# A change to a kernel

A Trainium2 kernel in raw Bass. Each change is traced through the code before it is run; then its result is given, and at the end why.

## The inputs

From the reference program:

~~~python
kernel_name = 'mk_macaron_d1_jaxref_r8_33ab12'
_drawn_inputs = setup_inputs
def setup_inputs(seed: int=0):
    np.random.seed(seed)
    _w = jnp.asarray
    def _L0_attn_setup():
        import jax, jax.numpy as jnp
        import numpy as np
        B, N, D = (4, 512, 128)
        EPS = 1e-05
        key = jax.random.key(seed)
        kx, kq, kk, kv, ka, kg, ko = jax.random.split(key, 7)
        s = D ** (-0.5)
        return {'x': jax.random.normal(kx, (B, N, D), dtype=jnp.float32), 'gamma': jnp.ones((D,), dtype=jnp.float32), 'wq': jax.random.normal(kq, (D, D), dtype=jnp.float32) * s, 'wk': jax.random.normal(kk, (D, D), dtype=jnp.float32) * s, 'wv': jax.random.normal(kv, (D, D), dtype=jnp.float32) * s, 'wa': jax.random.normal(ka, (D, 2 * D), dtype=jnp.float32) * s, 'wg': jax.random.normal(kg, (D, D), dtype=jnp.float32) * s, 'wo': jax.random.normal(ko, (D, D), dtype=jnp.float32) * s}
    _L0_attn_in = _L0_attn_setup()
    def _L0_ffn_setup():
        import jax, jax.numpy as jnp
        import numpy as np
        BLOCK = 16
        _GRID = jnp.array([0.0, 0.5, 1.0, 1.5, 2.0, 3.0, 4.0, 6.0], dtype=jnp.float32)
        _MID = jnp.array([0.25, 0.75, 1.25, 1.75, 2.5, 3.5, 5.0], dtype=jnp.float32)
        def fp4_quant_dequant(x):
            shape = x.shape
            xb = x.reshape(shape[:-1] + (shape[-1] // BLOCK, BLOCK))
            scale = jnp.max(jnp.abs(xb), axis=-1, keepdims=True) / 6.0
            scale = jnp.maximum(scale, jnp.float32(1e-12))
            xn = xb / scale
            idx = jnp.searchsorted(_MID, jnp.abs(xn))
            q = _GRID[idx] * jnp.sign(xn) * scale
            return q.reshape(shape)
        def fp4_linear(x, w):
            xq = fp4_quant_dequant(x)
            wq = fp4_quant_dequant(w)
            return jnp.einsum('bsk,nk->bsn', xq, wq)
        key = jax.random.key(seed)
        k1, k2, k3, k4 = jax.random.split(key, 4)
        H, I = (128, 352)
        x = jax.random.normal(k1, (4, 512, H), dtype=jnp.float32)
        w_gate = jax.random.normal(k2, (I, H), dtype=jnp.float32) * 0.02
        w_up = jax.random.normal(k3, (I, H), dtype=jnp.float32) * 0.02
        w_down = jax.random.normal(k4, (H, I), dtype=jnp.float32) * 0.02
        return {'x': x, 'w_gate': w_gate, 'w_up': w_up, 'w_down': w_down}
    _L0_ffn_in = _L0_ffn_setup()
    _d = {'L0_attn_x': _L0_attn_in['x'], 'L0_attn_gamma': _L0_attn_in['gamma'], 'L0_attn_wq': _L0_attn_in['wq'], 'L0_attn_wk': _L0_attn_in['wk'], 'L0_attn_wv': _L0_attn_in['wv'], 'L0_attn_wa': _L0_attn_in['wa'], 'L0_attn_wg': _L0_attn_in['wg'], 'L0_attn_wo': _L0_attn_in['wo'], 'L0_ffn_w_gate': _L0_ffn_in['w_gate'], 'L0_ffn_w_up': _L0_ffn_in['w_up'], 'L0_ffn_w_down': _L0_ffn_in['w_down']}
    _x0 = _d['L0_attn_x']
    _d['L0_attn_x'] = jax.random.normal(jax.random.fold_in(jax.random.key(seed), 1), (8, 256, 128), dtype=_x0.dtype)
    del _x0
    return _d
def setup_inputs(seed=0):
    import zlib
    import numpy as np
    out = dict(_drawn_inputs(seed))
    spreads = {'L0_attn_gamma': (1.0, 0.2)}
    factors = {'L0_ffn_w_gate': 4.936, 'L0_ffn_w_up': 4.626, 'L0_ffn_w_down': 4.722}
    for name, (base, spread) in spreads.items():
        noise = np.random.default_rng([zlib.crc32(name.encode()), seed]).standard_normal(out[name].shape)
        drawn = base * np.exp(spread * noise) if base else spread * noise
        out[name] = jnp.asarray(drawn.astype(out[name].dtype))
    for name, factor in factors.items():
        out[name] = (out[name] * factor).astype(out[name].dtype)
    return out
~~~

## The kernel

This version passes the check below. Parts that the changes do not touch are left out, as marked.

~~~python
from contextlib import ExitStack
import concourse.bass as bass
import numpy as np
from concourse import mybir
ALU = mybir.AluOpType
ACT = mybir.ActivationFunctionType
AX = mybir.AxisListType
F32 = mybir.dt.float32
BF16 = mybir.dt.bfloat16
I32 = mybir.dt.int32
P = 128
BANK = 512
BLOCK = 16
# ... lines 14 to 18 left out
FOURTH_SCALE = 2 * SQUARE_SCALE
# ... lines 20 to 26 left out
def macaron(nc, x, gamma, wq, wk, wv, wa, wg, wo, w_gate, w_up, w_down, out):
    B, N, D = x.shape
    I = w_gate.shape[0]
    assert D == P and N == 2 * P
    TILES = B * N // P
    PAIRS = TILES // 2
    PD = 2 * D
    PI = 2 * I
    QC = PD + PI
    QB = QC // BLOCK
    CH = [(c, min(P, I - c)) for c in range(0, I, P)]
    NCH = len(CH)
    GU_COLS = 2 * NCH * D
    W_COLS = GU_COLS + I
# ... lines 41 to 52 left out
    with ExitStack() as ctx:
# ... lines 54 to 58 left out
        x_tok = sb("x_tok", [P, TILES, D])
# ... lines 60 to 64 left out
        w_raw = sb("w_raw", [P, W_COLS])
        w_amax = sb("w_amax", [P, W_COLS // BLOCK])
        w_nscale = sb("w_nscale", [P, W_COLS // BLOCK])
        w_inv = sb("w_inv", [P, W_COLS // BLOCK])
        w_sq = sb("w_sq", [P, W_COLS], BF16)
        w_round = sb("w_round", [P, W_COLS])
        gate_T = sb("gate_T", [P, I])
        up_T = sb("up_T", [P, I])
        down_T = sb("down_T", [P, NCH, D])
        gamma_col = sb("gamma_col", [P, 1])
        gamma_s = sb("gamma_s", [P, 1])
        proj_raw = sb("proj_raw", [P, 6, D])
        proj_w = sb("proj_w", [P, 6, D])
        wo_sb = sb("wo_sb", [P, D])
# ... lines 79 to 85 left out
        q_in = sb("q_in", [P, 2, QC])
# ... lines 87 to 93 left out
        xh_T = sb("xh_T", [P, 2, 2, NCH + 1, P])
# ... lines 95 to 116 left out
        down_ps = psum[:, DN, 0:PD].rearrange("p (t d) -> p t d", d=D)
# ... lines 118 to 125 left out
        wd_in = sem("wd_in")
        proj_in = sem("proj_in")
# ... lines 128 to 132 left out
        gamma_ready = sem("gamma_ready")
        proj_ready = sem("proj_ready")
# ... lines 135 to 137 left out
        w_scaled = sem("w_scaled")
        w_inverse = sem("w_inverse")
        w_valued = sem("w_valued")
        w_squared = sem("w_squared")
        w_added = sem("w_added")
        w_rounded = sem("w_rounded")
        w_fp4ed = sem("w_fp4ed")
# ... lines 145 to 153 left out
        norm_ready = sem("norm_ready")
        x_normed = sem("x_normed")
        q_amaxed = sem("q_amaxed")
# ... lines 157 to 236 left out
        last_sq = [psum[:, UP + t, 0:I].bitcast(I32) for t in range(2)]
        LAST_DN = (GATE, TT)
        def last_cols(t):
            return slice(PD + t * I, PD + (t + 1) * I)
        def batch_bank(f, b):
            return TT + (b % 2 if f == 0 else 0)
        def norm_count(f, j):
            return 2 * (j // 2 + 1) + f * 2 * (CHUNKS + PAIRS)
        def blocks(ap):
            return ap.rearrange("p (b k) -> p b k", k=BLOCK)
        def spread(ap, n):
            return ap.unsqueeze(2).to_broadcast([P, n, BLOCK])
        block = ctx.enter_context(nc.Block())
        @block.sync
        def _(sp):
            for n in range(LOADS):
                sp.dma_start(x_tok[:, n * TL:(n + 1) * TL, :], x_v[:, n * TL:(n + 1) * TL, :]).then_inc(x_in[n], 16)
                if n == 0:
# ... lines 255 to 260 stand in the diff
            sp.dma_start(proj_raw[:, 0:2, :], wa.rearrange("k (c n) -> k c n", c=2)).then_inc(proj_in, 16)
            sp.dma_start(wo_sb[:, :], wo).then_inc(proj_in, 16)
            for i in range(LAST):
                sp.wait_ge(ffn_added, pair_of(1, i) + 1)
                sp.dma_start(out_v[:, 2 * i:2 * i + 2, :], x_tok[:, 2 * i:2 * i + 2, :]).then_inc(out_done, 16)
            sp.wait_ge(last_out, 1)
            sp.dma_start(out_v[:, 2 * LAST, :], x_tok[:, 2 * LAST, :]).then_inc(out_done, 16)
            sp.wait_ge(out_done, 16 * (PAIRS + 1))
        @block.tensor
        def _(pe):
            def turn_batch(f, b):
                q, (first, n) = batch(f, b), BATCHES[f][b]
                pe.wait_ge(q_fp4ed, q + 1)
                wait(pe, q_T_ready, q)
                if f > 0:
                    pe.wait_ge(y_ready, 1)
                for k in range(2 * n):
                    mm = nc.tensor.transpose(psum[:, batch_bank(f, b), k * P:(k + 1) * P], q_fp4[:, b % 2, k * D:(k + 1) * D],
                                             ident[:, :])
                mm.then_inc(q_turned, 1)
            def turn(f, s):
# ... lines 282 to 290 left out
                for t in range(2):
                    if f == 0 or carried < 0:
                        nc.tensor.transpose(psum[:, TT + t, NCH * P:(NCH + 1) * P], q_fp4[:, slot, t * D:(t + 1) * D], ident[:, :])
# ... lines 294 to 297 left out
            def x_T(j, t):
                if j < AHEAD:
                    return pre_T[:, j, t * P:(t + 1) * P]
                return xh_T[:, j % 2, t, NCH, :]
            def gate_mm(f, j, t):
                if t == 0:
                    pe.wait_ge(q_T_ready, round_of_x(f, j) + 1)
                    if f > 0 and j == 0:
                        pe.wait_ge(y_ready, 3)
                wait(pe, silu_ready, 2 * pair_of(f, j) + t)
                nc.tensor.matmul(psum[:, GATE, 0:I], x_T(j, t), gate_T[:, :], start=True, stop=True).then_inc(gate_done, 1)
            def up_mm(f, j):
                wait(pe, hid_ready, pair_of(f, j))
                if f > 0 and j == 0:
                    pe.wait_ge(y_ready, 2)
                    pe.wait_ge(attn_added, 3)
                for t in range(2):
                    mm = nc.tensor.matmul(psum[:, UP + t, 0:I], x_T(j, t), up_T[:, :], start=True, stop=True)
                mm.then_inc(up_done, 1)
            def down_mm(f, s):
                pe.wait_ge(q_T_ready, round_of(f, s) + 1)
                wait(pe, ffn_added, pair_of(f, s))
                if f > 0 and s == 0:
                    pe.wait_ge(attn_added, 4)
                for t in range(2):
                    for c, (at, n) in enumerate(CH):
                        mm = nc.tensor.matmul(psum[:, DN, t * D:(t + 1) * D], xh_T[0:n, s % 2, t, c, :], down_T[0:n, c, :],
# ... lines 325 to 331 stand in the diff
                mm.then_inc(w_turned, 1)
            def turn_a(i):
                pe.wait_ge(a_normed, 2 * i + 2)
                wait(pe, a_T_ready, i)
                for t in range(2):
                    at = (2 * i + t) * D
                    mm = nc.tensor.transpose(psum[:, A_XT, t * P:(t + 1) * P], a_norm[:, at:at + D], ident[:, :])
                mm.then_inc(a_turned, 1)
            def project_part(bank, i, weights):
                for half, w in enumerate(weights):
                    mm = nc.tensor.matmul(psum[:, bank[i % 2], half * N:(half + 1) * N], proj_w[:, w, :],
                                          a_T[:, i % AHEAD, :], start=True, stop=True)
                return mm
            def project_ri(i):
                pe.wait_ge(a_T_ready, i + 1)
                if i == 0:
                    pe.wait_ge(proj_ready, 1)
                    pe.wait_ge(silu_ready, 2 * PAIRS)
# ... lines 350 to 375 left out
            def project_out(c):
                pe.wait_ge(y_ready, c + 1)
                for t in range(CHUNK_TILES):
                    at = c * CHUNK + t * P
                    mm = nc.tensor.matmul(psum[:, OUT[c], t * D:(t + 1) * D], y_out[:, at:at + P], wo_sb[:, :],
                                          start=False, stop=True, skip_group_check=True)
                mm.then_inc(attn_out, 1)
            def ffn_step(f, s):
                if s + 3 < PAIRS:
                    up_mm(f, s + 3)
                turn(f, s)
                if s + 3 < PAIRS:
                    gate_mm(f, s + 3, 1)
                down_mm(f, s)
                if s + 4 < PAIRS:
                    gate_mm(f, s + 4, 0)
            def turn_weights(m):
                for c, (at, n) in enumerate(CH):
                    mm = nc.tensor.transpose(psum[:, (GATE, UP)[m], at:at + n],
# ... lines 395 to 414 stand in the diff
            turn_batch(0, 2)
            turn_down_weights()
            gate_mm(0, 2, 0)
            up_mm(0, 2)
            gate_mm(0, 2, 1)
            gate_mm(0, 3, 0)
            pe.wait_ge(w_ready, 4)
            for s in range(PAIRS - 2):
                ffn_step(0, s)
            project(0)
            turn(0, PAIRS - 2)
            project_ri(1)
            project_qk(1)
            turn(0, PAIRS - 1)
            down_mm(0, PAIRS - 2)
            project_vg(1)
            turn_a(4)
# ... lines 432 to 446 left out
            turn_batch(1, 0)
            gate_mm(1, 0, 0)
            up_mm(1, 0)
            gate_mm(1, 0, 1)
            project_x(CHUNKS - 1)
            gate_mm(1, 1, 0)
            gate_mm(1, 1, 1)
            turn_batch(1, 1)
            project_out(CHUNKS - 1)
            gate_mm(1, 2, 0)
            up_mm(1, 1)
            gate_mm(1, 2, 1)
            gate_mm(1, 3, 0)
            up_mm(1, 2)
            for s in range(LAST - 1):
                ffn_step(1, s)
# ... lines 463 to 475 left out
            for t in range(2):
                pe.wait_ge(last_T_ready, t + 1)
                for c, (at, n) in enumerate(CH):
                    mm = nc.tensor.matmul(psum[:, LAST_DN[t], 0:D], xh_T[0:n, LAST % 2, t, c, :], down_T[0:n, c, :],
                                          start=(c == 0), stop=(c == NCH - 1))
                mm.then_inc(last_down, 1)
        @block.scalar
        def _(act):
            def square_weights(n, a, b):
                act.wait_ge(w_valued, n)
                nc.scalar.activation(w_sq[:, a:b], w_raw[:, a:b], ACT.Square, scale=SQUARE_SCALE).then_inc(w_squared, 1)
            def turned_weights(m):
                act.wait_ge(w_turned, m + 1)
                nc.scalar.copy((gate_T, up_T)[m][:, :], psum[:, (GATE, UP)[m], 0:I]).then_inc(w_ready, 1)
            def down_weights():
                act.wait_ge(w_turned, 3)
                nc.scalar.copy(down_T[:, 0:NCH - 1, :], psum[:, DN, 0:(NCH - 1) * P].rearrange("p (c n) -> p c n", n=D)
                               ).then_inc(w_ready, 1)
                nc.scalar.copy(down_T[0:REST, NCH - 1, :], psum[0:REST, DN, (NCH - 1) * P:NCH * P]).then_inc(w_ready, 1)
            def norm_x(f, j, slot, at):
                act.wait_ge(norm_ready, norm_count(f, j))
                for t in range(2):
                    tile = 2 * j + t
                    nc.scalar.activation(q_in[:, slot, at + t * D:at + (t + 1) * D], x_tok[:, tile, :], ACT.Identity,
                                         scale=norm_scale[:, tile:tile + 1], bias=norm_shift[:, tile:tile + 1]
                                         ).then_inc(x_normed, 1)
            def square_batch(f, b):
                q, n = batch(f, b), BATCHES[f][b][1] * PD
                act.wait_ge(q_valued, q + 1)
                wait(act, q_rounded, q - 1)
                if f > 0:
                    act.wait_ge(attn_added, b + 1)
                nc.scalar.activation(sq_ps[:, b % 2 * CHUNK:b % 2 * CHUNK + n], q_val[:, b % 2, 0:n], ACT.Square,
                                     scale=FOURTH_SCALE).then_inc(q_squared, 1)
            def square(f, s):
# ... lines 511 to 513 left out
                nc.scalar.activation(sq_ps[:, lo:hi], q_val[:, q_slot(f, s), lo:hi], ACT.Square,
                                     scale=FOURTH_SCALE).then_inc(q_squared, 1)
# ... lines 516 to 520 left out
            def copy(f, s):
                act.wait_ge(q_turned, round_of(f, s) + 1)
                n = NCH + 1 if s + AHEAD < PAIRS else NCH
                nc.scalar.copy(xh_T[:, s % 2, :, 0:n, :].rearrange("p t c k -> p t (c k)"), psum[:, TT:TT + 2, 0:n * P]
                               ).then_inc(q_T_ready, 1)
            def silu_gate(f, j, t):
                act.wait_ge(gate_done, 2 * pair_of(f, j) + t + 1)
                wait(act, hid_ready, pair_of(f, j) - 1)
                nc.scalar.activation(silu[:, j % 2, t, :], psum[:, GATE, 0:I], ACT.Silu).then_inc(silu_ready, 1)
            def norm_a(i):
                act.wait_ge(norm_ready, 2 * (CHUNKS + i + 1))
                slot = q_slot(0, PAIRS - AHEAD + i)
                for t in range(2):
                    tile = 2 * i + t
                    out = q_fp4[:, slot, t * D:(t + 1) * D] if i < AHEAD else a_norm[:, tile * D:(tile + 1) * D]
                    nc.scalar.activation(out, x_tok[:, tile, :], ACT.Identity, scale=norm_scale[:, tile:tile + 1],
                                         bias=norm_shift[:, tile:tile + 1]).then_inc(a_normed, 1)
            def copy_a(i):
                if i < AHEAD:
                    act.wait_ge(q_turned, round_of(0, PAIRS - AHEAD + i) + 1)
                    turned = psum[:, TT:TT + 2, NCH * P:(NCH + 1) * P]
# ... lines 542 to 559 left out
                at = slice(i * N, (i + 1) * N)
                act.wait_ge(radius2_ready, i + 1)
                nc.scalar.activation(radii[:, :, at], a_sq[:, i % 2, :, :], ACT.Sqrt).then_inc(radius_ready, 1)
            def norm_later(f, s):
                if s + AHEAD < PAIRS:
                    norm_x(f, s + AHEAD, q_slot(f, s), 0)
            def ffn_step(f, s):
                copy(f, s)
                if f == 0 and s + AHEAD >= PAIRS:
                    copy_a(s + AHEAD - PAIRS)
                if s + 3 < PAIRS:
                    silu_gate(f, s + 3, 1)
                if s + 4 < PAIRS:
                    silu_gate(f, s + 4, 0)
                if f == 0 and 0 <= s + AHEAD + 1 - PAIRS < AHEAD:
                    norm_a(s + AHEAD + 1 - PAIRS)
                if s + 2 < PAIRS:
                    square(f, s + 2)
# ... lines 578 to 605 stand in the diff
            down_weights()
            silu_gate(0, 2, 1)
            norm_later(0, 2)
            silu_gate(0, 3, 0)
            square(0, 1)
            norm_later(0, 3)
            for s in range(PAIRS - 2):
                ffn_step(0, s)
            norm_a(3)
            act.wait_ge(consts, 3)
            nc.scalar.activation(warm[:, :], half_pi[:, :], ACT.Sqrt)
            take_ri(0)
            copy(0, PAIRS - 2)
            copy_a(2)
            take_qk(0)
            take_gate(0)
            magnitude(0)
            norm_a(4)
# ... lines 624 to 650 left out
            def turn_fraction(c):
# ... lines 652 to 654 left out
                nc.scalar.activation(low, tangent[:, at], ACT.Arctan, scale=2.0).then_inc(atan_ready, 1)
                nc.scalar.activation(psum[:, HIGH[c], :], radius[:, at], ACT.Tanh, scale=0.5).then_inc(tanh_ready, 1)
                act.wait_ge(atan_ready, c + 1)
                nc.scalar.activation(low, low, ACT.Copy, scale=float(1.0 / np.pi)).then_inc(turn_ready, 1)
# ... lines 659 to 661 left out
            def waves(c):
# ... lines 663 to 665 left out
                nc.scalar.activation(sine[:, at], turns[:, at], ACT.Sin, scale=float(2 * np.pi)).then_inc(sin_ready, 1)
                act.wait_ge(abs_ready, c + 1)
                nc.scalar.activation(psum[:, LOW[c], :], cosine[:, at], ACT.Sin, scale=float(-2 * np.pi),
# ... lines 669 to 700 left out
            norm_x(1, 0, 0, 0)
            norm_x(1, 1, 0, PD)
            x_back(1)
            square_batch(1, 0)
            norm_x(1, 2, 1, 0)
            norm_x(1, 3, 1, PD)
            x_back(2)
            copy_batch(1, 0)
            square_batch(1, 1)
            silu_gate(1, 0, 0)
            silu_gate(1, 0, 1)
            norm_later(1, 0)
            norm_later(1, 1)
            silu_gate(1, 1, 0)
            silu_gate(1, 1, 1)
            copy_batch(1, 1)
            x_back(3)
            silu_gate(1, 2, 0)
            silu_gate(1, 2, 1)
            square(1, 0)
            silu_gate(1, 3, 0)
# ... lines 722 to 724 left out
            for s in range(LAST - 2):
                ffn_step(1, s)
            copy(1, LAST - 2)
            act.wait_ge(hid_ready, 2 * PAIRS)
            for t in range(2):
                act.wait_ge(last_valued, t + 1)
                nc.scalar.activation(last_sq[t], q_val[:, LAST_SLOT, last_cols(t)], ACT.Square,
                                     scale=FOURTH_SCALE).then_inc(last_squared, 1)
            copy(1, LAST - 1)
            act.wait_ge(down_ready, 2 * PAIRS - 2)
            for t in range(2):
                act.wait_ge(last_turned, t + 1)
                nc.scalar.copy(xh_T[:, LAST % 2, t, 0:NCH, :].rearrange("p c k -> p (c k)"), psum[:, SQ + t, 0:NCH * P]
# ... lines 738 to 741 left out
        def _(pool):
            def layer_norm_scale(f, c):
                n = CHUNK_TILES
                at = slice(c * n, (c + 1) * n)
                turned = f * CHUNKS + c + 1
                count = turned + f * PAIRS
                pool.wait_ge(varied, turned * n)
                nc.gpsimd.tensor_scalar(norm_sq[:, at], mean_var[:, at, 1], EPS, None, ALU.add).then_inc(norm_squared, 1)
                nc.gpsimd.tensor_scalar(norm_shift[:, at], mean_var[:, at, 0], -1.0, None, ALU.mult).then_inc(mean_turned, 1)
                pool.wait_ge(norm_squared, count)
                nc.gpsimd.tensor_tensor(norm_scale[:, at], norm_sq[:, at], minus_half[:, 0:n], ALU.pow).then_inc(norm_ready, 1)
                pool.wait_ge(mean_turned, count)
                pool.wait_ge(norm_ready, 2 * count - 1)
                nc.gpsimd.tensor_tensor(norm_shift[:, at], norm_shift[:, at], norm_scale[:, at], ALU.mult
                                        ).then_inc(norm_ready, 1)
            def value(q, slot, lo, hi):
                n = (hi - lo) // BLOCK
                pool.wait_ge(q_inverse, q + 1)
                nc.gpsimd.tensor_tensor(blocks(q_val[:, slot, lo:hi]), blocks(q_in[:, slot, lo:hi]),
                                        spread(q_inv[:, slot, lo // BLOCK:hi // BLOCK], n), ALU.mult).then_inc(q_valued, 1)
            def fp4(q, slot, lo, hi):
                n = (hi - lo) // BLOCK
                pool.wait_ge(q_rounded, q + 1)
                pool.wait_ge(q_scaled, 2 * q + 2)
# ... lines 766 to 771 stand in the diff
                nc.gpsimd.tensor_scalar(pair_sq[:, i, :], pair_mean_var[:, i, :, 1], D + EPS, EPS * EPS,
                                        ALU.mult, ALU.add).then_inc(norm_squared, 1)
                nc.gpsimd.tensor_scalar(norm_shift[:, at], pair_mean_var[:, i, :, 0], -1.0, None, ALU.mult
                                        ).then_inc(mean_turned, 1)
                pool.wait_ge(norm_squared, CHUNKS + i + 1)
                nc.gpsimd.tensor_tensor(norm_scale[:, at], pair_sq[:, i, :], minus_half[:, 0:2], ALU.pow
                                        ).then_inc(norm_ready, 1)
                pool.wait_ge(mean_turned, CHUNKS + i + 1)
                pool.wait_ge(norm_ready, 2 * (CHUNKS + i) + 1)
                nc.gpsimd.tensor_tensor(norm_shift[:, at], norm_shift[:, at], norm_scale[:, at], ALU.mult
                                        ).then_inc(norm_ready, 1)
            def value_batch(f, b):
                value(batch(f, b), b % 2, 0, BATCHES[f][b][1] * PD)
            def fp4_batch(f, b):
                fp4(batch(f, b), b % 2, 0, BATCHES[f][b][1] * PD)
            def ffn_step(f, d):
                if d < PAIRS:
                    value(round_of(f, d), q_slot(f, d), *cols_of(d))
                if f == 0 and d in (5, 6):
                    attn_norm_scale(d - 4)
                if 1 <= d <= PAIRS:
                    fp4(round_of(f, d - 1), q_slot(f, d - 1), *cols_of(d - 1))
                if f == 0 and d == 4:
                    attn_norm_scale(0)
                if f == 0 and d in (6, 7):
                    attn_norm_scale(d - 3)
            nc.gpsimd.memset(warm[:, :], 0.0).then_inc(warm_zero, 1)
            nc.gpsimd.memset(ident[:, :], 0.0).then_inc(ident_zero, 1)
            nc.gpsimd.memset(minus_half[:, :], -0.5).then_inc(consts, 1)
            nc.gpsimd.memset(half_pi[:, :], float(np.pi / 2)).then_inc(consts, 1)
            nc.gpsimd.memset(zeros[:, :], 0.0).then_inc(consts, 1)
            pool.wait_ge(ident_zero, 1)
            nc.gpsimd.affine_select(out=ident[:, :], in_=ident[:, :], compare_op=ALU.not_equal, fill=1.0,
# ... lines 805 to 822 stand in the diff
            def gated(c):
                at = slice(c * CHUNK, (c + 1) * CHUNK)
                pool.wait_ge(qk_copied, 2 * c + 2)
                pool.wait_ge(gate_ready, c + 1)
                nc.gpsimd.tensor_tensor(q_gate[:, at], q_gate[:, at], gate[:, at], ALU.mult).then_inc(q_gate_ready, 1)
            def radius_square(i):
                pool.wait_ge(a_squared, i + 1)
                nc.gpsimd.tensor_tensor(a_sq[:, i % 2, 1, :], a_sq[:, i % 2, 0, :], a_sq[:, i % 2, 1, :], ALU.add
                                        ).then_inc(radius2_ready, 1)
            def half_tangent(i):
                at = slice(i * N, (i + 1) * N)
                pool.wait_ge(inverse_ready, i + 1)
                pool.wait_ge(y_half_ready, i + 1)
                nc.gpsimd.tensor_tensor(tangent[:, at], y_half[:, at], denom[:, at], ALU.mult).then_inc(tangent_ready, 1)
            radius_square(0)
            attn_norm_scale(5)
            half_tangent(0)
            radius_square(1)
# ... lines 841 to 848 left out
            def sine_kv(c):
                at = slice(c * CHUNK, (c + 1) * CHUNK)
                pool.wait_ge(sin_ready, c + 1)
                nc.gpsimd.tensor_tensor(y_half[:, at], kv[:, at], sine[:, at], ALU.mult).then_inc(kv_sined, 1)
            def sine_back(c):
                at = slice(c * CHUNK, (c + 1) * CHUNK)
                pool.wait_ge(scanned, 2 * c + 1)
                nc.gpsimd.tensor_tensor(y_half[:, at], sine[:, at], tangent[:, at], ALU.mult).then_inc(sin_back, 1)
# ... lines 857 to 864 left out
            layer_norm_scale(1, 0)
            gated(2)
            sine_back(2)
            value_batch(1, 0)
            layer_norm_scale(1, 1)
            gated(3)
            fp4_batch(1, 0)
            value_batch(1, 1)
            layer_norm_scale(1, 2)
            sine_back(3)
            fp4_batch(1, 1)
            ffn_step(1, 0)
            layer_norm_scale(1, 3)
            value(round_of(1, 1), q_slot(1, 1), *cols_of(1))
            fp4(round_of(1, 0), q_slot(1, 0), *cols_of(0))
            for d in range(2, LAST):
                ffn_step(1, d)
            pool.wait_ge(q_inverse, LAST_ROUND + 1)
            n = I // BLOCK
            for t in range(2):
                at = last_cols(t)
                nc.gpsimd.tensor_tensor(blocks(q_val[:, LAST_SLOT, at]), blocks(q_in[:, LAST_SLOT, at]),
                                        spread(q_inv[:, LAST_SLOT, at.start // BLOCK:at.stop // BLOCK], n), ALU.mult
# ... lines 888 to 890 left out
            for t in range(2):
                at = last_cols(t)
                pool.wait_ge(last_rounded, t + 1)
                nc.gpsimd.tensor_tensor(blocks(q_fp4[:, LAST_SLOT, at]), blocks(q_round[:, LAST_SLOT, at]),
                                        spread(q_nscale[:, LAST_ROUND % 3, at.start // BLOCK:at.stop // BLOCK], n), ALU.mult
                                        ).then_inc(last_fp4ed, 1)
        @block.vector
        def _(dve):
            nc.vector.memset(psum[REST:P, TT:TT + 2, (NCH - 1) * P:NCH * P], 0.0).then_inc(h_pad, 1)
            nc.vector.memset(w_raw[REST:P, (NCH - 1) * D:NCH * D], 0.0).then_inc(w_pad, 1)
            nc.vector.memset(w_raw[REST:P, (2 * NCH - 1) * D:2 * NCH * D], 0.0).then_inc(w_pad, 1)
# ... lines 902 to 909 left out
            def block_amax(amax, src):
                return nc.vector.tensor_reduce(amax, blocks(src), AX.X, ALU.max, apply_absolute_value=True)
# ... lines 912 to 915 left out
            def scales(q, slot, lo, hi):
                a, b = lo // BLOCK, hi // BLOCK
# ... lines 918 to 921 left out
                nc.vector.tensor_scalar(q_inv[:, slot, a:b], q_amax[:, slot, a:b], 4 * SIXTH * TIE_DOWN,
                                        4 * SCALE_MIN * TIE_DOWN, ALU.mult, ALU.max).then_inc(q_scaled, 1)
                wait(dve, q_fp4ed, q - 2)
                nc.vector.tensor_scalar(q_nscale[:, q % 3, a:b], q_amax[:, slot, a:b], -4 * SIXTH, -4 * SCALE_MIN,
                                        ALU.mult, ALU.min).then_inc(q_scaled, 1)
# ... lines 927 to 940 left out
            def batch_scales(f, b):
                scales(batch(f, b), b % 2, 0, BATCHES[f][b][1] * PD)
            def batch_rounding(f, b):
                n = BATCHES[f][b][1] * PD
                rounding(batch(f, b), b % 2, 0, n, sq_ps[:, b % 2 * CHUNK:b % 2 * CHUNK + n])
            def hidden(f, j):
                dve.wait_ge(silu_ready, 2 * pair_of(f, j) + 2)
                dve.wait_ge(up_done, pair_of(f, j) + 1)
                nc.vector.tensor_tensor(q_in[:, q_slot(f, j), PD:QC].rearrange("p (t n) -> p t n", t=2), silu[:, j % 2, :, :], up_ps,
                                        ALU.mult).then_inc(hid_ready, 1)
            def leave(f, j):
                at = x_tok[:, 2 * j:2 * j + 2, :]
                dve.wait_ge(down_ready, pair_of(f, j) + 1)
                nc.vector.scalar_tensor_tensor(out=at, in0=down_ps, scalar=0.5, in1=at, op0=ALU.mult, op1=ALU.add
# ... lines 955 to 962 left out
            def after_hidden(f, d):
                if d < PAIRS:
                    dve.wait_ge(hid_ready, pair_of(f, d) + 1)
                    scales(round_of(f, d), q_slot(f, d), *cols_of(d))
                if d >= 3:
                    leave(f, d - 3)
                if 1 <= d <= PAIRS:
                    lo, hi = cols_of(d - 1)
                    rounding(round_of(f, d - 1), q_slot(f, d - 1), lo, hi, sq_ps[:, lo:hi])
                if f == 0 and d >= 3:
                    attn_stats(d - 3)
            def ffn_step(f, d):
                if d < PAIRS:
                    hidden(f, d)
                after_hidden(f, d)
            def weights(n, a, b):
                ba, bb = a // BLOCK, b // BLOCK
                w, amax, nscale, inv = w_raw[:, a:b], w_amax[:, ba:bb], w_nscale[:, ba:bb], w_inv[:, ba:bb]
                def w_amax_scale():
                    block_amax(amax, w).then_inc(w_amaxed, 1)
                    dve.wait_ge(w_amaxed, n)
                    nc.vector.tensor_scalar(nscale, amax, -SIXTH, -SCALE_MIN, ALU.mult, ALU.min).then_inc(w_scaled, 1)
                    nc.vector.tensor_scalar(inv, amax, SIXTH * TIE_DOWN, SCALE_MIN * TIE_DOWN, ALU.mult, ALU.max
# ... lines 986 to 1005 stand in the diff
                nc.vector.tensor_scalar(side[:, at], psum[:, A_RI[slot], 0:N], 0.0, 0.5, ALU.is_ge, ALU.subtract
                                        ).then_inc(side_ready, 1)
                dve.wait_ge(side_ready, i + 1)
                nc.vector.tensor_tensor(y_half[:, at], side[:, at], psum[:, A_RI[slot], N:2 * N], ALU.mult
                                        ).then_inc(y_half_ready, 1)
                dve.wait_ge(qk_copied, i + 1)
                dve.wait_ge(gate_copied, i + 1)
                nc.vector.tensor_tensor(kv[:, at], qk[:, 1, at], psum[:, A_VG[slot], 0:N], ALU.mult
                                        ).then_inc(kv_ready, 1)
            def inverse(i):
                at = slice(i * N, (i + 1) * N)
                dve.wait_ge(radius_ready, i + 1)
                nc.vector.scalar_tensor_tensor(out=denom[:, at], in0=radii[:, 0, at], scalar=TINY, in1=radius[:, at],
# ... lines 1019 to 1059 stand in the diff
                from_psum(i)
                inverse(i)
                if i < 2:
                    ffn_step(0, PAIRS + 1 + i)
            def angle(c):
                dve.wait_ge(turn_ready, c + 1)
                nc.vector.tensor_tensor_scan(tangent[:, c * CHUNK:(c + 1) * CHUNK], psum[:, LOW[c], :], zeros[:, :], 0.0,
                                             ALU.add, ALU.add).then_inc(angle_ready, 1)
            def coefficient(c):
                high = psum[:, HIGH[c], :]
                dve.wait_ge(tanh_ready, c + 1)
                nc.vector.scalar_tensor_tensor(out=high, in0=high, scalar=1.0, in1=side[:, c * CHUNK:(c + 1) * CHUNK],
                                               op0=ALU.add, op1=ALU.mult).then_inc(coef_ready, 1)
                dve.wait_ge(coef_ready, c + 1)
                nc.vector.memset(high.rearrange("p (b n) -> p b n", n=N)[:, :, 0:1], 0.0).then_inc(coef_cut, 1)
            def fraction(c):
                at = slice(c * CHUNK, (c + 1) * CHUNK)
                dve.wait_ge(whole_ready, c + 1)
                dve.wait_ge(angle_ready, c + 1)
                nc.vector.scalar_tensor_tensor(out=turns[:, at], in0=psum[:, LOW[c], :].bitcast(I32), scalar=-1.0, in1=tangent[:, at],
                                               op0=ALU.mult, op1=ALU.add).then_inc(frac_ready, 1)
# ... lines 1081 to 1093 left out
            def cosine_kv(c):
                at = slice(c * CHUNK, (c + 1) * CHUNK)
                dve.wait_ge(cos_ready, c + 1)
                nc.vector.tensor_tensor(denom[:, at], kv[:, at], psum[:, LOW[c], :], ALU.mult).then_inc(kv_cosined, 1)
            def scans(c):
# ... lines 1099 to 1101 left out
                nc.vector.tensor_tensor_scan(tangent[:, at], psum[:, HIGH[c], :], y_half[:, at], 0.0, ALU.mult, ALU.add
                                             ).then_inc(scanned, 1)
                dve.wait_ge(kv_cosined, c + 1)
                nc.vector.tensor_tensor_scan(recip[:, at], psum[:, HIGH[c], :], denom[:, at], 0.0, ALU.mult, ALU.add
                                             ).then_inc(scanned, 1)
            def recombine(c):
# ... lines 1108 to 1111 left out
                nc.vector.tensor_tensor(low, low, recip[:, at], ALU.mult).then_inc(cos_back, 1)
# ... lines 1113 to 1117 left out
                nc.vector.tensor_tensor(y_out[:, at], low, q_gate[:, at], ALU.mult).then_inc(y_ready, 1)
# ... lines 1119 to 1130 left out
            batch_scales(1, 0)
            add_attn(1)
            recombine(2)
            batch_rounding(1, 0)
            batch_scales(1, 1)
# ... lines 1136 to 1138 left out
            batch_rounding(1, 1)
            recombine(3)
            ffn_step(1, 0)
            add_attn(3)
            for d in range(1, PAIRS):
                ffn_step(1, d)
# ... lines 1145 to 1153 left out
            for t in range(2):
                at = x_tok[:, 2 * LAST + t, :]
                dve.wait_ge(last_down, t + 1)
                nc.vector.scalar_tensor_tensor(out=at, in0=psum[:, LAST_DN[t], 0:D], scalar=0.5, in1=at, op0=ALU.mult, op1=ALU.add
# ... lines 1158 to 1178 left out
~~~

## The check

Each version is built for the chip and then run in the instruction-level simulator with its race detector on. The run must end, and the outputs must be finite and agree with the reference within bounds. A version can fail by a data race, a semaphore race, a deadlock, NaN or inf, wrong values, a read of memory that it has not written, or a refusal by the build. The simulator fills memory that was never written with NaN and refuses most reads of bytes that still belong to an earlier tile.

## Change 1, to the kernel above

~~~diff
--- before.py
+++ after.py
@@ -255,6 +255,8 @@
                     sp.dma_start(w_raw[:, NCH * D:(2 * NCH - 1) * D].rearrange("p (c k) -> p c k", k=D),
                                  w_up[0:(NCH - 1) * P, :].rearrange("(c p) k -> p c k", p=P)).then_inc(w_in, 16)
                     sp.dma_start(w_raw[0:REST, (2 * NCH - 1) * D:2 * NCH * D], w_up[(NCH - 1) * P:I, :]).then_inc(w_in, 16)
+                if n == 1:
+                    sp.dma_start(w_raw[:, GU_COLS:W_COLS], w_down).then_inc(wd_in, 16)
             sp.dma_start(gamma_col[:, :], gamma.rearrange("(p o) -> p o", o=1)).then_inc(gamma_in, 16)
             for n, w in enumerate((wq, wk, wv, wg)):
                 sp.dma_start(proj_raw[:, 2 + n, :], w).then_inc(proj_in, 16)
@@ -325,7 +327,7 @@
                                               start=(c == 0), stop=(c == NCH - 1))
                 mm.then_inc(down_ready, 1)
             def turn_down_weights():
-                pe.wait_ge(w_fp4ed, 2)
+                pe.wait_ge(w_fp4ed, 3)
                 for c, (at, n) in enumerate(CH):
                     mm = nc.tensor.transpose(psum[0:n, DN, c * P:(c + 1) * P],
                                              w_raw[:, GU_COLS + at:GU_COLS + at + n], ident[:, :])
@@ -395,20 +397,21 @@
                                              w_raw[0:n, (m * NCH + c) * D:(m * NCH + c + 1) * D], ident[0:n, 0:n])
                 mm.then_inc(w_turned, 1)
             pe.wait_ge(ident_ready, 1)
-            pe.wait_ge(w_valued, 1)
-            for n in range(36):
+            pe.wait_ge(w_inverse, 1)
+            for n in range(30):
                 nc.tensor.transpose(psum[:, DN, 0:P], ident[:, :], ident[:, :])
             pe.wait_ge(w_fp4ed, 1)
             turn_weights(0)
+            pe.wait_ge(w_fp4ed, 2)
+            turn_weights(1)
             pe.wait_ge(h_pad, 1)
             turn_batch(0, 0)
-            turn_weights(1)
             pe.wait_ge(w_ready, 1)
             gate_mm(0, 0, 0)
+            turn_batch(0, 1)
+            gate_mm(0, 0, 1)
             pe.wait_ge(w_ready, 2)
             up_mm(0, 0)
-            turn_batch(0, 1)
-            gate_mm(0, 0, 1)
             gate_mm(0, 1, 0)
             gate_mm(0, 1, 1)
             up_mm(0, 1)
@@ -578,28 +581,31 @@
             act.dma_start(w_raw[:, 0:(NCH - 1) * D].rearrange("p (c k) -> p c k", k=D),
                           w_gate[0:(NCH - 1) * P, :].rearrange("(c p) k -> p c k", p=P)).then_inc(w_in, 16)
             act.dma_start(w_raw[0:REST, (NCH - 1) * D:NCH * D], w_gate[(NCH - 1) * P:I, :]).then_inc(w_in, 16)
-            act.dma_start(w_raw[:, GU_COLS:W_COLS], w_down).then_inc(wd_in, 16)
             act.wait_ge(warm_zero, 1)
             nc.scalar.activation(warm[:, :], warm[:, :], ACT.Silu)
             norm_x(0, 0, 0, 0)
             norm_x(0, 1, 1, 0)
             square_weights(1, 0, GU_COLS)
+            norm_x(0, 2, 0, 0)
             square_batch(0, 0)
             square_batch(0, 1)
-            norm_x(0, 2, 0, 0)
             norm_x(0, 3, 0, PD)
             turned_weights(0)
+            turned_weights(1)
             copy_batch(0, 0)
-            turned_weights(1)
             silu_gate(0, 0, 0)
             copy_batch(0, 1)
+            square_weights(2, GU_COLS, W_COLS)
             silu_gate(0, 0, 1)
+            square_batch(0, 2)
+            silu_gate(0, 1, 0)
             norm_later(0, 0)
-            silu_gate(0, 1, 0)
-            square_batch(0, 2)
-            square_weights(2, GU_COLS, W_COLS)
             silu_gate(0, 1, 1)
             norm_later(0, 1)
+            act.wait_ge(gamma_ready, 1)
+            act.wait_ge(proj_in, 16 * 6)
+            nc.scalar.activation(proj_w[:, :, :], proj_raw[:, :, :], ACT.Copy, scale=gamma_s[:, 0:1]
+                                 ).then_inc(proj_ready, 1)
             square(0, 0)
             copy_batch(0, 2)
             silu_gate(0, 2, 0)
@@ -766,6 +772,18 @@
                 wait(pool, q_turned, q - 1)
                 nc.gpsimd.tensor_tensor(blocks(q_fp4[:, slot, lo:hi]), blocks(q_round[:, slot, lo:hi]),
                                         spread(q_nscale[:, q % 3, lo // BLOCK:hi // BLOCK], n), ALU.mult).then_inc(q_fp4ed, 1)
+            def w_value(n, a, b):
+                pool.wait_ge(w_inverse, n)
+                nc.gpsimd.tensor_tensor(blocks(w_raw[:, a:b]), blocks(w_raw[:, a:b]),
+                                        spread(w_inv[:, a // BLOCK:b // BLOCK], (b - a) // BLOCK), ALU.mult
+                                        ).then_inc(w_valued, 1)
+            def down_fp4():
+                a, b = GU_COLS, W_COLS
+                pool.wait_ge(w_scaled, 4)
+                pool.wait_ge(w_rounded, 2)
+                nc.gpsimd.tensor_tensor(blocks(w_raw[:, a:b]), blocks(w_round[:, a:b]),
+                                        spread(w_nscale[:, a // BLOCK:b // BLOCK], (b - a) // BLOCK), ALU.mult
+                                        ).then_inc(w_fp4ed, 1)
             def attn_norm_scale(i):
                 at = slice(2 * i, 2 * i + 2)
                 pool.wait_ge(pair_varied, 2 * i + 2)
@@ -805,18 +823,21 @@
                                     base=0, pattern=[[-1, P]], channel_multiplier=1).then_inc(ident_ready, 1)
             pool.wait_ge(consts, 1)
             layer_norm_scale(0, 0)
+            w_value(1, 0, GU_COLS)
+            layer_norm_scale(0, 1)
             value_batch(0, 0)
             value_batch(0, 1)
-            layer_norm_scale(0, 1)
-            fp4_batch(0, 0)
-            fp4_batch(0, 1)
             pool.wait_ge(gamma_in, 16)
             nc.gpsimd.tensor_scalar(gamma_s[:, :], gamma_col[:, :], float(np.float32(np.sqrt(D))), None, ALU.mult
                                     ).then_inc(gamma_ready, 1)
+            fp4_batch(0, 0)
+            fp4_batch(0, 1)
+            w_value(2, GU_COLS, W_COLS)
+            value_batch(0, 2)
             layer_norm_scale(0, 2)
-            value_batch(0, 2)
+            down_fp4()
+            fp4_batch(0, 2)
             ffn_step(0, 0)
-            fp4_batch(0, 2)
             layer_norm_scale(0, 3)
             for d in range(1, PAIRS + 1):
                 ffn_step(0, d)
@@ -986,20 +1007,19 @@
                                             ).then_inc(w_scaled, 1)
                     dve.wait_ge(w_scaled, 2 * n)
                     nc.vector.reciprocal(inv, inv).then_inc(w_inverse, 1)
-                def w_value():
-                    dve.wait_ge(w_inverse, n)
-                    nc.vector.tensor_tensor(blocks(w), blocks(w), spread(inv, bb - ba), ALU.mult).then_inc(w_valued, 1)
                 def w_add():
                     dve.wait_ge(w_squared, n)
                     round_add(w_round[:, a:b], w_sq[:, a:b], w, MAGIC).then_inc(w_added, 1)
                 def w_subtract():
                     dve.wait_ge(w_added, n)
                     round_subtract(w_round[:, a:b], w_sq[:, a:b], MAGIC).then_inc(w_rounded, 1)
-                def w_fp4():
-                    dve.wait_ge(w_rounded, n)
-                    nc.vector.tensor_tensor(blocks(w), blocks(w_round[:, a:b]), spread(nscale, bb - ba), ALU.mult
-                                            ).then_inc(w_fp4ed, 1)
-                return w_amax_scale, w_value, w_add, w_subtract, w_fp4
+                return w_amax_scale, w_add, w_subtract
+            def gate_up_fp4(m):
+                a, b = m * NCH * D, (m + 1) * NCH * D
+                dve.wait_ge(w_rounded, 1)
+                nc.vector.tensor_tensor(blocks(w_raw[:, a:b]), blocks(w_round[:, a:b]),
+                                        spread(w_nscale[:, a // BLOCK:b // BLOCK], (b - a) // BLOCK), ALU.mult
+                                        ).then_inc(w_fp4ed, 1)
             def from_psum(i):
                 at, slot = slice(i * N, (i + 1) * N), i % 2
                 dve.wait_ge(a_squared, i + 1)
@@ -1019,41 +1039,36 @@
                                                op0=ALU.max, op1=ALU.add).then_inc(denom_ready, 1)
                 dve.wait_ge(denom_ready, i + 1)
                 nc.vector.reciprocal(denom[:, at], denom[:, at]).then_inc(inverse_ready, 1)
-            w_amax_scale, w_value, w_add, w_subtract, w_fp4 = weights(1, 0, GU_COLS)
+            w_amax_scale, w_add, w_subtract = weights(1, 0, GU_COLS)
             dve.wait_ge(x_in[0], 16)
             chunk_stats(0, 0)
             dve.wait_ge(w_in, 16 * 4)
             dve.wait_ge(w_pad, 2)
             w_amax_scale()
-            w_value()
             dve.wait_ge(x_in[1], 16)
             chunk_stats(0, 1)
             batch_scales(0, 0)
             batch_scales(0, 1)
             w_add()
             w_subtract()
+            gate_up_fp4(0)
+            gate_up_fp4(1)
             batch_rounding(0, 0)
-            w_fp4()
             batch_rounding(0, 1)
+            w_amax_scale, w_add, w_subtract = weights(2, GU_COLS, W_COLS)
+            dve.wait_ge(wd_in, 16)
+            w_amax_scale()
+            batch_scales(0, 2)
             dve.wait_ge(x_in[2], 16)
             chunk_stats(0, 2)
-            batch_scales(0, 2)
-            w_amax_scale, w_value, w_add, w_subtract, w_fp4 = weights(2, GU_COLS, W_COLS)
-            dve.wait_ge(wd_in, 16)
-            w_amax_scale()
-            w_value()
-            ffn_step(0, 0)
-            batch_rounding(0, 2)
             w_add()
             w_subtract()
-            w_fp4()
+            hidden(0, 0)
+            batch_rounding(0, 2)
+            after_hidden(0, 0)
             dve.wait_ge(x_in[3], 16)
             chunk_stats(0, 3)
             ffn_step(0, 1)
-            dve.wait_ge(gamma_ready, 1)
-            dve.wait_ge(proj_in, 16 * 6)
-            nc.vector.tensor_scalar(proj_w[:, :, :], proj_raw[:, :, :], gamma_s[:, 0:1], None, ALU.mult
-                                    ).then_inc(proj_ready, 1)
             for d in range(2, PAIRS + 1):
                 ffn_step(0, d)
             for i in range(PAIRS):
~~~

### Trace

1. Hunks, in the diff's order.
 - SP: the `w_down` load into `w_raw[:, GU_COLS:W_COLS]` (`wd_in`) moves here from the ACT queue, at n == 1.
 - PE `turn_down_weights`: `w_fp4ed` threshold goes from 2 to 3.
 - PE start: 30 warm-up transposes into DN behind `w_inverse` 1; `turn_weights(0)`, then `w_fp4ed` 2 and `turn_weights(1)`; `turn_batch(0, 1)` and `gate_mm(0, 0, 1)` come before `up_mm(0, 0)`.
 - ACT start: `norm_x(0, 2, 0, 0)` moves ahead of both square batches; `square_weights(2)` moves earlier; the `proj_w` scaling arrives (`proj_ready`).
 - Pool: new `w_value` (`w_valued`) and `down_fp4` (`w_fp4ed`); `layer_norm_scale(0, 1)` moves before `value_batch(0, 0)`; `gamma_s`, `value_batch(0, 2)` and `fp4_batch(0, 2)` move.
 - DVE: `w_value` and `w_fp4` are removed, `gate_up_fp4(m)` added; the weights(2) sequence moves; the `proj_w` scaling is removed.

2. SP load. Does the `w_down` load overlap gate or up bytes? It starts at `GU_COLS`, where the up weights end. DVE's `dve.wait_ge(wd_in, 16)` stands before the second `w_amax_scale()`, and Pool's `w_value(2, ...)` waits for `w_inverse` 2, which follows from that. Closed.

3. `w_fp4ed` now has two incrementing engines: DVE twice, Pool once. Could Pool's increment satisfy PE's wait for 1 or 2? `down_fp4` waits `pool.wait_ge(w_rounded, 2)`. The second `w_subtract()` comes after both `gate_up_fp4` calls on DVE, and the Trainium skill's TensorE page gives the VectorE queue as strict FIFO. Its VectorE page warns that same-engine order does not make data visible, but there is a separate chain here. The second `w_add` waits for `w_squared` 2; ACT issues `square_weights(2)` only after `copy_batch(0, 1)`, which needs `turn_batch(0, 1)`. PE issues that after its own `pe.wait_ge(w_fp4ed, 2)`. So the counts 1 and 2 have already been consumed when Pool adds the third.

4. `gate_up_fp4` data. It writes `w_raw` in place over columns m·NCH·D to (m+1)·NCH·D from `w_round`. The last readers of those bytes are ACT's square and DVE's `w_add`. `w_add` waits `w_squared` 1, `w_subtract` waits `w_added` 1, and `dve.wait_ge(w_rounded, 1)` closes the rest. `w_nscale` was ordered by the `w_scaled` wait in `w_amax_scale`. The Pool multiply's `w_raw` writes reach ACT through `w_valued` and DVE through `w_squared`. The removed DVE wait on `w_inverse` reappears on Pool.

5. PE start. `turn_weights(0)` and `(1)` write banks GATE and UP, and ACT's `turned_weights` read them. `gate_mm(0, 0, 0)` overwrites GATE after `w_ready` 1, and `up_mm(0, 0)` overwrites UP after `w_ready` 2; the second wait precedes `up_mm`. `gate_mm(0, 0, 1)` waits `silu_ready` 1. Batch banks are TT and TT+1, so the two batches do not collide.

6. ACT start, first trips. `norm_x(0, 0, 0, 0)` waits `norm_ready` norm_count(0, 0) = 2 and writes `q_in[:, 0, 0:256]` over t = 0, 1. `norm_x(0, 1, 1, 0)` waits for 2 and writes slot 1. Next comes `square_weights(1, ...)`, which waits `w_valued` 1. Then the moved `norm_x(0, 2, 0, 0)` waits norm_count(0, 2) = 2·(1 + 1) = 4 and writes `q_in[:, 0, 0:256]` again, the very bytes of pair 0.

7. Have the readers of pair 0's copy finished by then? They are Pool's `value_batch(0, 0)`, that is `value(0, 0, 0, n·PD)` reading `blocks(q_in[:, slot, lo:hi])`, and the block maximum behind DVE's `batch_scales(0, 0)`, whose reading lines are left out. Before the change, `square_batch(0, 0)` stood in front of this norm, and its `act.wait_ge(q_valued, q + 1)` waited for Pool's read; `square_batch(0, 1)` did so for slot 1. After the change both stand behind it.

8. Does `norm_ready` 4 carry that order instead? Pool now runs `layer_norm_scale(0, 0)`, `w_value(1, 0, GU_COLS)`, `layer_norm_scale(0, 1)`, then `value_batch(0, 0)`. The count reaches 4 inside `layer_norm_scale(0, 1)`, in front of the read. Formerly `layer_norm_scale(0, 1)` followed the two value batches.

9. Does `w_valued` 1 carry it? `w_value(1)` also precedes `value_batch(0, 0)`, and needs only `w_inverse` 1, which DVE raises before `batch_scales(0, 0)`. Does `varied` carry it? `layer_norm_scale(0, 1)` waits on `chunk_stats(0, 1)`, which DVE also runs before `batch_scales(0, 0)`. No count that ACT waits for in front of the write is raised after either read.

10. In time: after `norm_ready` 4, ACT is free to write as soon as its weight square ends. Pool's read still waits for `q_inverse` 1, behind DVE's maxima, scales and reciprocal. The write in `nc.scalar.activation(q_in[:, slot, at + t * D:...` is therefore unordered with the Pool read of the same SBUF bytes. Pair 2's values could be quantised as pair 0, but the missing order exists whatever the timing. This is a data race on `q_in` slot 0.

11. `norm_x(0, 3, 0, PD)` stays behind both square batches. `norm_later(0, 0)` and `norm_later(0, 1)` follow `square_batch(0, 2)`, which waits `q_valued` 3, so slots 0 and 1 have been read by then.

12. Could a deadlock come first? ACT's first blocks need `w_valued` 1, from `w_inverse` 1, from DVE after `chunk_stats(0, 0)` and the weight loads. `norm_ready` 4 needs only `chunk_stats(0, 1)`. DVE's `w_add` needs `w_squared` 1, issued before the moved norm. Further on, `down_fp4` needs `w_squared` 2, which ACT reaches after `copy_batch(0, 1)`; Pool's `fp4_batch(0, 1)` and `w_value(2)` precede it. `hidden(0, 0)` needs `silu_ready` 2 and `up_done` 1, both reachable. No cycle appears in the printed lines.

13. `proj_w` on ACT. `act.wait_ge(gamma_ready, 1)` and `act.wait_ge(proj_in, 16 * 6)` move with it. The per-partition scale is an operand form that the Trainium skill's ScalarE page allows, and all operands are in SBUF. Six loads of 16 meet 96.

14. Weighing. The weight path and `w_fp4ed` counts hold. The moved `norm_x(0, 2, 0, 0)` lost its only order against `value_batch(0, 0)`, and moving `layer_norm_scale(0, 1)` earlier removed the other. The forecast is that the race detector reports ACT's write of `q_in` slot 0 against a read by DVE or Pool, before any output comparison.

Verdict before the run: it fails with a data race (chance of passing: 4 in 100).

### Result

The version failed with a data race.

~~~text
RaceCondition: Single-core race (core 0)
WRITE(q_in) without proper synchronization with prior op READ(q_in) which is DVE instruction #24, but this WRITE is only synchronized with DVE instructions through #23.
Prior Instruction I-1556 : DVE TensorReduce wait:S[x_normed]>=2 out=[dt.float32@q_amax_set:[[120, 128], [1, 16]]] in=[dt.float32@q_in_set:[[1920, 128], [16, 16], [1, 16]]] op=AluOpType.max axis=AxisListType.X apply_absolute_value=True  update:S[q_amaxed]++1
Current Instruction I-735 : ACT Activation wait:S[norm_ready]>=4 out=[dt.float32@q_in_set:[[1920, 128], [1, 128]]] in=[dt.float32@x_tok_set+512:[[2048, 128], [1, 128]], dt.float32@norm_shift_set+4:[[16, 128], [1, 1]], dt.float32@norm_scale_set+4:[[16, 128], [1, 1]], 0] func=ActivationFunctionType.Identity  update:S[x_normed]++1
~~~

## Trying a fix

Step 7 found it: the message's ACT write of `q_in`, behind only `norm_ready` 4, is `norm_x(0, 2, 0, 0)`; DVE #24 is the slot-0 maximum. The write must follow `q_valued` 1. `square_batch(0, 0)` supplies that; restoring the old place behind `square_batch(0, 1)` is unnecessary.

~~~diff
--- before.py
+++ after.py
@@ -587,6 +587,6 @@
             norm_x(0, 1, 1, 0)
             square_weights(1, 0, GU_COLS)
+            square_batch(0, 0)
             norm_x(0, 2, 0, 0)
-            square_batch(0, 0)
             square_batch(0, 1)
             norm_x(0, 3, 0, PD)
~~~

`q_valued` 1 follows Pool's read, and through `q_inverse` 1 also DVE's maximum, so both readers precede the write. Pool raises `norm_ready` 4 before either value batch, hence no new cycle. `norm_x(0, 3, 0, PD)` and later norms keep their waits, and `x_normed` keeps its order. Remaining risk is a second fault in the moved weight sequence or in left-out waits, but the printed chains there close. Chance of passing: 85 in 100.

The patched version passed the check.

The pass confirms that slot 0's refill may stand between the two square batches; the patched version was not run on a chip. It cures the fault. The refill no longer precedes `square_batch(0, 0)` but still precedes `square_batch(0, 1)`. "behind only `norm_ready` 4" is false: ACT had also waited for `w_valued` 1, which is ordered after neither read. That `q_inverse` 1 follows DVE's maximum rests on left-out lines. No other printed place needs mending.

## Why change 1 failed

The rule is the Trainium skill's overview page's: engines run in parallel and only semaphores order them. Before the change two orders protected the slot: the `q_valued` wait on ACT in front of the refill, and Pool's `layer_norm_scale(0, 1)` behind the value batches. A chip is exposed too; Pool's later read of pair 0 could take pair 2's values (not run).

The trace in hindsight. The forecast was right, by the real cause. Steps 6 to 9 decided it. Step 10 dwelt on Pool's read; the message names DVE's reduce, which steps 7 and 14 also included.

Step 14 is false in "lost its only order": there had been two, as step 8 itself shows.

Step 3's claim that `copy_batch(0, 1)` needs `turn_batch(0, 1)` rests on left-out lines, as does step 7's DVE read, now confirmed. The patched version's pass settles the deadlock doubt of step 12 for its own ACT order in the simulator; the failing order was not run to its end.

To carry over. When a producer that refills a buffer slot is moved earlier on its queue, list the waits of every instruction it passes, and check that some remaining wait is raised only after each reader of the old contents, including where the signalling engine's own order also changed.
